# A change to a kernel

A Trainium2 kernel in Tile. Each change is traced through the code before it is run; then its result is given, and at the end why.

## The inputs

From the reference program:

~~~python
kernel_name = 'mk_adj_preln_d2_adj_256_1b63d0'
def setup_inputs(seed: int = 0):
    np.random.seed(seed)
    _w = jnp.asarray
    def _rec_inputs():
        import jax
        import jax.numpy as jnp
        _gk = jax.random.key(seed)
        x = -0.000929 + 1 * jax.random.normal(jax.random.fold_in(_gk, 1), (16, 1024, 256), jnp.float32)
        _w = (1.0 + jnp.arange(1024, dtype=jnp.float32)) ** -0.5
        _w = _w / _w.mean()
        _pij = jnp.clip(0.03125 * _w[:, None] * _w[None, :], 0.0, 1.0)
        _a = jax.random.uniform(jax.random.fold_in(_gk, 2), (16, 1024, 1024)) < _pij
        adj = _a.astype(jnp.int32)
        return x, adj
    x, adj = _rec_inputs()
    def _L0_gnn_setup():
        import jax, jax.numpy as jnp
        import numpy as np
        B, N, E, H = (2, 2048, 256, 4)
        DK = E // H
        key = jax.random.key(seed)
        ks = jax.random.split(key, 7)
        xav = lambda k, shape, fan_in, fan_out: jax.random.uniform(k, shape, minval=-1.0, maxval=1.0, dtype=jnp.float32) * np.sqrt(6.0 / (fan_in + fan_out))
        return {'node_embeddings': jax.random.normal(ks[0], (B, N, E), dtype=jnp.float32), 'adjacency_matrices': jax.random.randint(ks[1], (B, N, N), 0, 2, dtype=jnp.int32), 'Wq': xav(ks[2], (H, E, DK), E, DK), 'Wk': xav(ks[3], (H, E, DK), E, DK), 'Wv': xav(ks[4], (H, E, DK), E, DK), 'Wo': xav(ks[5], (E, E), E, E), 'bo': jnp.zeros((E,), dtype=jnp.float32)}
    _L0_gnn_all = _L0_gnn_setup()
    _L0_gnn_in = {k: v for k, v in _L0_gnn_all.items() if k in ('Wq', 'Wk', 'Wv', 'Wo', 'bo', )}
    del _L0_gnn_all
    def _L1_gnn_setup():
        import math
        import jax, jax.numpy as jnp
        import numpy as np
        B, N, E, H = (1, 4096, 256, 8)
        D = E // H
        key = jax.random.key(seed)
        ks = jax.random.split(key, 10)
        s = 1.0 / math.sqrt(E)
        return {'x': jax.random.normal(ks[0], (B, N, E), dtype=jnp.float32), 'adjacency': jax.random.randint(ks[1], (B, N, N), 0, 2, dtype=jnp.int32), 'Wq': jax.random.normal(ks[2], (E, E), dtype=jnp.float32) * s, 'bq': jnp.zeros((E,), dtype=jnp.float32), 'Wk': jax.random.normal(ks[3], (E, E), dtype=jnp.float32) * s, 'bk': jnp.zeros((E,), dtype=jnp.float32), 'Wv': jax.random.normal(ks[4], (E, E), dtype=jnp.float32) * s, 'bv': jnp.zeros((E,), dtype=jnp.float32), 'Wo': jax.random.normal(ks[5], (E, E), dtype=jnp.float32) * s, 'bo': jnp.zeros((E,), dtype=jnp.float32)}
    _L1_gnn_all = _L1_gnn_setup()
    _L1_gnn_in = {k: v for k, v in _L1_gnn_all.items() if k in ('Wq', 'bq', 'Wk', 'bk', 'Wv', 'bv', 'Wo', 'bo', )}
    del _L1_gnn_all
    return {
        "x": x,
        "adj": adj,
        "L0_gnn_Wq": _L0_gnn_in["Wq"],
        "L0_gnn_Wk": _L0_gnn_in["Wk"],
        "L0_gnn_Wv": _L0_gnn_in["Wv"],
        "L0_gnn_Wo": _L0_gnn_in["Wo"],
        "L0_gnn_bo": _L0_gnn_in["bo"],
        "L1_gnn_Wq": _L1_gnn_in["Wq"],
        "L1_gnn_bq": _L1_gnn_in["bq"],
        "L1_gnn_Wk": _L1_gnn_in["Wk"],
        "L1_gnn_bk": _L1_gnn_in["bk"],
        "L1_gnn_Wv": _L1_gnn_in["Wv"],
        "L1_gnn_bv": _L1_gnn_in["bv"],
        "L1_gnn_Wo": _L1_gnn_in["Wo"],
        "L1_gnn_bo": _L1_gnn_in["bo"],
    }
~~~

## The kernel

This version passes the check below.

~~~python
import math
from contextlib import ExitStack
import concourse.bass as bass
import concourse.tile as tile
from concourse import mybir
from concourse.bass import ts
from concourse.masks import make_identity
from concourse._compat import with_exitstack
F32 = mybir.dt.float32
BF16 = mybir.dt.bfloat16
I32 = mybir.dt.int32
F8 = mybir.dt.float8e4
AF = mybir.ActivationFunctionType
ALU = mybir.AluOpType
PSUM = bass.MemoryType.PSUM
P = 128
EPS = 1e-5
HEADS = (4, 8)
LEAD = 2
LARGE = ("k", "q", "values", "end_half")
COUNTS = ("count", "count_added")
SUM_MIN, SUM_MAX = 1e-15, 1e15
BIG = 1e20
MASKED = 1e30
MIN_INIT = 1e28
class Weights:
    pass
def load_weights(nc, const, a):
    w, loads = Weights(), []
    def mat(src, name):
        t = const.tile([P, 2, 256], F32, tag=name, name=name)
        loads.append((t, src.rearrange("(c p) f -> p c f", p=P)))
        return t
    def row(src, name):
        t = const.tile([P, 256], F32, tag=name, name=name)
        loads.append((t, src.partition_broadcast(P)))
        return t
    def col(src, name):
        t = const.tile([P, 2], F32, tag=name, name=name)
        loads.append((t, src.rearrange("(c p) -> p c", p=P)))
        return t
    w.k, w.q, w.v, w.o = [], [], [], []
    def mats(layer):
        for kind, of in (("k", w.k), ("q", w.q), ("v", w.v), ("o", w.o)):
            of.append(mat(a[f"w{kind}{layer}"], f"w{kind}{layer}"))
    mats(0)
    w.bo = [row(a["bo0"], "bo0"), row(a["bo1"], "bo1")]
    w.bq = col(a["bq1"], "bq1")
    w.bk = col(a["bk1"], "bk1")
    w.bv = col(a["bv1"], "bv1")
    mats(1)
    w.ident = const.tile([P, P], F32, tag="ident", name="ident")
    make_identity(nc, w.ident)
    w.ones = const.tile([P, 64], F32, tag="ones", name="ones")
    nc.gpsimd.memset(w.ones, 1.0)
    w.mhalf = const.tile([P, 4], F32, tag="mhalf", name="mhalf")
    nc.gpsimd.memset(w.mhalf, -0.5)
    return w, loads
def fast_program(ctx, tc, a, w, loads, chk):
    nc = tc.nc
    x, adj, out = a["x"], a["adj"], a["out"]
    B, N, E = x.shape
    NT = N // P
    QH = N // 512
    xp = ctx.enter_context(tc.tile_pool(name="xp", bufs=3))
    adjp = ctx.enter_context(tc.tile_pool(name="adjp", bufs=1))
    actp = ctx.enter_context(tc.tile_pool(name="actp", bufs=2))
    work = ctx.enter_context(tc.tile_pool(name="work", bufs=2))
    pp = ctx.enter_context(tc.tile_pool(name="pp", bufs=2))
    small = ctx.enter_context(tc.tile_pool(name="small", bufs=2))
    ps_s = ctx.enter_context(tc.tile_pool(name="ps_s", bufs=3, space=PSUM))
    ps_o = ctx.enter_context(tc.tile_pool(name="ps_o", bufs=1, space=PSUM))
    dram = ctx.enter_context(
        tc.tile_pool(name="dram", bufs=4, space=bass.MemoryType.DRAM)
    )
    nc.vector.memset(chk, 1.0)
    nc.scalar.activation(chk, chk, AF.Identity)
    def psum_pair(name):
        return ps_s.tile([P, 2, 512], F32, tag="ps_s", name=name)
    xs = {}
    def open_x(b, half):
        t = xp.tile([P, 4, E], F32, tag=f"x{half}", name=f"x_{b}_{half}")
        nc.sync.dma_start(t, x[b, ts(half, 512), :].rearrange("(t p) e -> p t e", p=P))
        xs[b, half] = t
    class Mask:
        def __init__(self, b):
            self.b, self.src, self.flipped, self.m = b, {}, {}, {}
        def load(self, t, at=None):
            if at is None:
                at = adjp.tile([P, N], BF16, tag="adj", name=f"adj_{self.b}_{t}")
            self.src[t] = at
            nc.gpsimd.dma_start(at, adj[self.b, ts(t, P), :])
        def flip(self, t, to=None):
            if to is None:
                to = adjp.tile([P, NT, P], BF16, tag="adjT", name=f"adjT_{self.b}_{t}")
            self.flipped[t] = to
            nc.sync.dma_start_transpose(to, self.src.pop(t))
        def put(self, t):
            qh = t // 4
            if t % 4 == 0:
                self.m[qh] = actp.tile(
                    [P, NT, 512], F8, tag="mask", bufs=5, name=f"mask_{self.b}_{qh}"
                )
            nc.scalar.activation(
                self.m[qh][:, :, ts(t % 4, P)], self.flipped.pop(t), AF.Identity,
                bias=w.mhalf[:, 0:1], saturate=False,
            )
        def second(self, u):
            m = self.m[u // 4][:, ts(u % 4, 2), :]
            nc.vector.tensor_scalar(
                m, m, -0.5, 0.5, op0=ALU.not_equal, op1=ALU.subtract, saturate=False
            )
    class Inputs:
        def __init__(self, b, layer):
            self.b, self.layer, self.n = b, layer, f"{b}_{layer}"
            self.hn, self.hT, self.mv, self.rstd, self.shift = {}, {}, {}, {}, {}
            self.qT = {}
        def stats(self, half, tiles=range(4)):
            n = f"{self.n}_{half}"
            if 0 in tiles:
                self.mv[half] = small.tile([P, 4, 2], F32, tag="mv", name=f"mv_{n}")
            mv = self.mv[half]
            for i in tiles:
                stats = small.tile(
                    [P, nc.vector.BN_STATS_DIM], F32, tag="stats", name=f"st_{n}_{i}"
                )
                nc.vector.bn_stats(stats, xs[self.b, half][:, i, :])
                nc.vector.bn_aggr(mv[:, i, :], stats)
            if 3 in tiles:
                ve = small.tile([P, 4], F32, tag="ve", name=f"ve_{n}")
                nc.vector.tensor_scalar_add(ve, mv[:, :, 1], EPS)
                self.rstd[half] = small.tile([P, 4], F32, tag="rstd", bufs=4, name=f"rstd_{n}")
                nc.gpsimd.tensor_tensor(self.rstd[half], ve, w.mhalf, ALU.pow)
                less = small.tile([P, 4], F32, tag="less", name=f"less_{n}")
                nc.vector.tensor_scalar_mul(less, mv[:, :, 0], -1.0)
                self.shift[half] = small.tile([P, 4], F32, tag="shift", bufs=4, name=f"shift_{n}")
                nc.gpsimd.tensor_mul(self.shift[half], less, self.rstd[half])
        def norm(self, half, tiles=range(4)):
            n = f"{self.n}_{half}"
            if 0 in tiles:
                self.hn[half] = work.tile([P, 4, E], F32, tag="hn", bufs=1, name=f"hn_{n}")
            for i in tiles:
                nc.scalar.activation(
                    self.hn[half][:, i, :], xs[self.b, half][:, i, :], AF.Relu,
                    bias=self.shift[half][:, i : i + 1], scale=self.rstd[half][:, i : i + 1],
                )
        def add_bias(self, half):
            rows = xs[self.b, half]
            nc.gpsimd.dma_start(
                rows, w.bo[self.layer].unsqueeze(1).to_broadcast([P, 4, E]), accum_op=ALU.add
            )
        def turn(self, half):
            hn = self.hn.pop(half)
            self.hT[half] = actp.tile([P, 2, 512], F32, tag="hT", name=f"hT_{self.n}_{half}")
            pt = psum_pair(f"ph_{self.n}_{half}")
            for c in range(2):
                for i in range(4):
                    nc.tensor.transpose(pt[:, c, ts(i, P)], hn[:, i, ts(c, P)], w.ident)
            nc.scalar.copy(self.hT[half], pt)
        def kq(self, half, is_q):
            if half == 0 and not is_q:
                self.kT = actp.tile([P, 2, N], F32, tag="kT", name=f"kT_{self.n}")
                self.v = actp.tile([P, NT, E], F32, tag="v", name=f"v_{self.n}")
            if is_q:
                to = self.qT[half] = actp.tile(
                    [P, 2, 512], F32, tag="qT", bufs=3, name=f"qT_{self.n}_{half}"
                )
            else:
                to = self.kT[:, :, ts(half, 512)]
            wt = w.q if is_q else w.k
            pq = psum_pair(f"pq_{self.n}_{half}_{int(is_q)}")
            for m in range(2):
                for c in range(2):
                    nc.tensor.matmul(
                        pq[:, m, :], wt[self.layer][:, c, ts(m, P)], self.hT[half][:, c, :],
                        start=(c == 0), stop=(c == 1),
                    )
            if self.layer == 0:
                if is_q:
                    nc.vector.tensor_copy(to, pq)
                else:
                    nc.scalar.copy(to, pq)
            else:
                for m in range(2):
                    if is_q:
                        nc.vector.tensor_scalar_add(to[:, m, :], pq[:, m, :], w.bq[:, m : m + 1])
                    else:
                        nc.scalar.activation(
                            to[:, m, :], pq[:, m, :], AF.Identity, bias=w.bk[:, m : m + 1]
                        )
        def k(self, half):
            self.kq(half, False)
        def q(self, half):
            self.kq(half, True)
        def values(self, half):
            pv = psum_pair(f"pv_{self.n}_{half}").rearrange("p a (t e) -> p (a t) e", e=E)
            for i in range(4):
                for c in range(2):
                    nc.tensor.matmul(
                        pv[:, i, :], self.hT[half][:, c, ts(i, P)], w.v[self.layer][:, c, :],
                        start=(c == 0), stop=(c == 1),
                    )
            nc.scalar.copy(self.v[:, ts(half, 4), :], pv)
    class Step:
        pass
    class Group:
        def __init__(self, inp, mask, qh, g, half):
            self.inp, self.mask, self.qh, self.g, self.half = inp, mask, qh, g, half
            self.layer = inp.layer
            self.D = E // HEADS[self.layer]
            self.per = P // self.D
            self.scale = 1.0 / math.sqrt(self.D)
            self.n = f"{inp.n}_{qh}_{g}"
            self.n_f = self.per * 512 // P
            self.last = qh == QH - 1 and g == 1
            self.hurry = False
            self.brief = self.last
        def steps(self):
            n_j = NT if self.layer else NT // 2
            for j in range(n_j):
                st = Step()
                st.gr, st.j, st.n, st.last = self, j, f"{self.n}_{j}", j == n_j - 1
                yield st
        def count(self, p, start, stop):
            if start:
                self.s = ps_o.tile([P, 512], F32, tag="pz", name=f"pz_{self.n}")
            for r in range(self.per):
                nc.tensor.matmul(
                    self.s[r * self.D : (r + 1) * self.D, :], w.ones[:, : self.D], p[:, r, :],
                    start=start, stop=stop,
                )
        def count_added(self):
            self.count(self.t, True, True)
        def copy_out(self):
            self.ob = work.tile([P, 512], F32, tag="o", name=f"o_{self.n}")
            nc.scalar.copy(self.ob, self.o)
        def lanes(self, t):
            return t.rearrange("r (c f) -> (r c) f", f=self.n_f)
        def spread(self):
            s = work.tile([P, 512], F32, tag="s", bufs=1, name=f"s_{self.n}")
            nc.scalar.copy(s, self.s)
            sd = dram.tile([self.per, 512], F32, tag=f"sd{self.layer}", name=f"sd_{self.n}")
            nc.sync.dma_start(sd, s.rearrange("(r d) q -> r d q", d=self.D)[:, 0, :])
            self.sn = small.tile([P, self.n_f], F32, tag="sn", name=f"sn_{self.n}")
            nc.sync.dma_start(self.sn, self.lanes(sd))
        def invert(self):
            vn = small.tile([P, self.n_f], F32, tag="vn", name=f"vn_{self.n}")
            nc.vector.reciprocal(vn, self.sn)
            vd = dram.tile([self.per, 512], F32, tag=f"vd{self.layer}", name=f"vd_{self.n}")
            nc.sync.dma_start(self.lanes(vd), vn)
            self.inv = work.tile([P, 512], F32, tag="inv", bufs=1, name=f"inv_{self.n}")
            for r in range(self.per):
                nc.sync.dma_start(
                    self.inv[r * self.D : (r + 1) * self.D, :], vd[r].partition_broadcast(self.D)
                )
        def test(self):
            c = chk[:, : self.n_f]
            for bound, op in ((SUM_MIN, ALU.is_ge), (SUM_MAX, ALU.is_le)):
                nc.vector.scalar_tensor_tensor(
                    out=c, in0=self.sn, scalar=bound, in1=c, op0=op, op1=ALU.mult
                )
        def normalize(self):
            if self.g == 0:
                self.half.cat = work.tile([P, 2, 512], F32, tag="cat", bufs=1, name=f"cat_{self.n}")
            nc.gpsimd.tensor_mul(self.half.cat[:, self.g, :], self.ob, self.inv)
        def finish(self):
            inp, qh = self.inp, self.qh
            inv = work.tile([P, 512], F32, tag="inv", bufs=1, name=f"inv_{self.n}")
            py = psum_pair(f"py_{self.n}").rearrange("p a (t e) -> p (a t) e", e=E)
            rows, cat = xs[inp.b, qh], self.half.cat
            dst = out[inp.b, ts(qh, 512), :].rearrange("(t p) e -> p t e", p=P)
            for h in range(2):
                q = ts(h, 256)
                nc.vector.reciprocal(inv[:, q], self.s[:, q])
                nc.vector.tensor_mul(cat[:, self.g, q], self.ob[:, q], inv[:, q])
                for i in (2 * h, 2 * h + 1):
                    for c in range(2):
                        nc.tensor.matmul(
                            py[:, i, :], cat[:, c, ts(i, P)], w.o[self.layer][:, c, :],
                            start=(c == 0), stop=(c == 1),
                        )
            for h in range(2):
                t = ts(h, 2)
                nc.vector.tensor_add(rows[:, t, :], py[:, t, :], rows[:, t, :])
                nc.sync.dma_start(dst[:, t, :], rows[:, t, :])
        def end_half(self):
            inp, qh = self.inp, self.qh
            py = psum_pair(f"py_{self.n}").rearrange("p a (t e) -> p (a t) e", e=E)
            for i in range(4):
                for c in range(2):
                    nc.tensor.matmul(
                        py[:, i, :], self.half.cat[:, c, ts(i, P)], w.o[self.layer][:, c, :],
                        start=(c == 0), stop=(c == 1),
                    )
            rows = xs[inp.b, qh]
            nc.vector.tensor_add(rows, py, rows)
            if self.layer:
                nc.sync.dma_start(
                    out[inp.b, ts(qh, 512), :].rearrange("(t p) e -> p t e", p=P), rows
                )
    def scores(st):
        gr = st.gr
        D = gr.D
        st.ps = [psum_pair(f"ps_{st.n}_{i}") for i in range(2)]
        st.blocks = []
        for i in range(4):
            r, kt = (i, st.j) if gr.layer else (i % 2, 2 * st.j + i // 2)
            st.blocks.append((r, kt))
            nc.tensor.matmul(
                st.ps[i // 2][:, i % 2, :],
                gr.inp.kT[r * D : (r + 1) * D, gr.g, ts(kt, P)],
                gr.inp.qT[gr.qh][r * D : (r + 1) * D, gr.g, :],
                start=True, stop=True,
            )
    def exponentials(st, between):
        gr = st.gr
        odd = st.j % 2
        st.p = pp.tile([P, 4, 512], F32, tag=f"p{odd}", bufs=2 if odd else 7, name=f"p_{st.n}")
        for i in range(2):
            half = st.p[:, ts(i, 2), :]
            kt = st.blocks[2 * i][1]
            nc.vector.scalar_tensor_tensor(
                out=half,
                in0=gr.mask.m[gr.qh][:, kt, :].unsqueeze(1).to_broadcast([P, 2, 512]),
                scalar=BIG, in1=st.ps[i], op0=ALU.mult, op1=ALU.min,
            )
            nc.scalar.activation(half, half, AF.Exp, scale=gr.scale)
            if i == 0:
                for f in between:
                    f()
    def weigh(st):
        gr = st.gr
        D = gr.D
        if st.j == 0:
            gr.o = ps_o.tile([P, 512], F32, tag="po", name=f"po_{gr.n}")
        for i, (r, kt) in enumerate(st.blocks):
            h = gr.g * gr.per + r
            nc.tensor.matmul(
                gr.o[r * D : (r + 1) * D, :], gr.inp.v[:, kt, h * D : (h + 1) * D],
                st.p[:, i, :], start=(kt == 0), stop=(kt == NT - 1),
            )
    def add_tiles(one, two):
        a, b = one.p[:, 0:2, :], one.p[:, 2:4, :]
        nc.vector.tensor_add(a, a, b)
        engine = nc.vector if one.j else nc.gpsimd
        engine.tensor_add(b, two.p[:, 0:2, :], two.p[:, 2:4, :])
        nc.gpsimd.tensor_add(a, a, b)
        if one.j:
            nc.gpsimd.tensor_add(a, a, one.gr.t)
        one.gr.t = a
    def layer_steps(inp, mask):
        steps = []
        for qh in range(QH):
            half = Step()
            for g in range(2):
                steps += Group(inp, mask, qh, g, half).steps()
        return steps
    class Stream:
        def __init__(self, steps):
            self.steps, self.due = steps, {}
        def large(self, i):
            return any(
                f.__name__ in LARGE for f, _ in self.due.get(i, [])
            )
        def later(self, i, f, *args):
            self.due.setdefault(i, []).append((f, args))
        def rank(self, entry):
            return entry[0].__name__ in ("turn", *LARGE)
        def run(self):
            steps = self.steps
            n = len(steps)
            waiting = []
            for i in range(n + LEAD):
                now = steps[i] if i < n else None
                if i >= LEAD:
                    waiting.append(steps[i - LEAD])
                if now:
                    scores(now)
                copies = []
                if i % 2 or not self.large(i):
                    for st in waiting:
                        weigh(st)
                    for st in waiting:
                        if st.gr.layer:
                            self.count_steps(i, st)
                        if st.last:
                            copies.append(st.gr.copy_out)
                            self.end_group(i, st.gr)
                    waiting = []
                due = self.due.pop(i, [])
                for f, args in due:
                    if f.__name__ in COUNTS:
                        f(*args)
                if now:
                    exponentials(now, copies)
                else:
                    for f in copies:
                        f()
                if i % 2 and 3 <= i <= n and steps[i - 2].gr.layer == 0:
                    add_tiles(steps[i - 3], steps[i - 2])
                for f, args in sorted(due, key=self.rank):
                    if f.__name__ not in COUNTS:
                        f(*args)
            while self.due:
                for f, args in self.due.pop(min(self.due)):
                    f(*args)
        def accumulate(self, one, two):
            nc.gpsimd.dma_start(one, two, accum_op=ALU.add)
        def count_steps(self, i, st):
            gr, j = st.gr, st.j
            if gr.hurry and j >= NT - 2:
                if st.last:
                    self.counted(i, gr)
                gr.count(st.p, False, st.last)
            elif j % 2:
                one = self.steps[i - LEAD - 1].p
                if not gr.brief and j == 7:
                    self.accumulate(gr.two, gr.one)
                nc.gpsimd.tensor_add(one, one, st.p)
                if gr.hurry:
                    self.later(i + 2, gr.count, one, j == 1, False)
                elif j == 1:
                    gr.one = one
                elif j == 3:
                    self.accumulate(one, gr.one)
                    gr.one = one
                    if gr.brief:
                        self.later(i + 6, gr.count, one, True, False)
                elif gr.brief:
                    self.later(i + (4 if j == 5 else 2), gr.count, one, False, st.last)
                elif j == 5:
                    gr.two = one
                else:
                    self.later(i + 3, self.accumulate, one, gr.two)
                    self.later(i + 8, gr.count, one, True, True)
        def counted(self, i, gr):
            for entry in [e for e in self.due.get(i, []) if e[0] == gr.count]:
                self.due[i].remove(entry)
                gr.count(*entry[1])
        def end_group(self, i, gr):
            if gr.hurry:
                for f in (gr.spread, gr.finish, gr.test):
                    self.later(i, f)
                return
            if gr.layer == 0:
                self.later(i + 4, gr.count_added)
                at = 4, 5, 7, 9
            else:
                at = (2, 4, 6, 9) if gr.brief else (8, 10, 12, 15)
            for k, f in zip(at, (gr.spread, gr.invert, gr.normalize)):
                self.later(i + k, f)
            self.later(i + at[1] + 1, gr.test)
            if gr.g == 1:
                self.later(i + at[3], gr.end_half)
    def open_w(n):
        for _ in range(n):
            t, src = loads.pop(0)
            nc.sync.dma_start(t, src)
    masks = [Mask(b) for b in range(B)]
    inputs = [[Inputs(b, layer) for b in range(B)] for layer in range(2)]
    mask, inp = masks[0], inputs[0][0]
    open_x(0, 0)
    stage = [pp.tile([P, 4, N], BF16, tag="p0", bufs=7, name=f"adj_0{i}") for i in range(4)]
    stage_t = pp.tile([P, 4, NT, P], BF16, tag="p1", bufs=2, name="adjT_0")
    def load(u):
        masks[u // NT].load(u % NT, stage[u // 4][:, u % 4, :])
    for u in range(4):
        load(u)
    open_w(3)
    open_x(0, 1)
    inp.stats(0)
    inp.norm(0)
    inp.stats(1)
    inp.turn(0)
    def flip(u):
        masks[u // NT].flip(u % NT, stage_t[:, u, :, :] if u < 4 else None)
    def put(u):
        masks[u // NT].put(u % NT)
    flip(0)
    flip(1)
    open_w(1)
    inp.k(0)
    inp.norm(1)
    for u in range(4, NT):
        load(u)
    inp.q(0)
    inp.turn(1)
    put(0)
    put(1)
    inp.values(0)
    flip(2)
    open_x(1, 0)
    flip(3)
    open_w(5)
    open_x(1, 1)
    inp.k(1)
    put(2)
    put(3)
    inp.q(1)
    inp.values(1)
    open_w(len(loads))
    for half in range(QH):
        inp.add_bias(half)
    def bias_of_v():
        pb = psum_pair("pb")[:, 0, :E]
        for c in range(2):
            nc.tensor.matmul(
                pb, w.bv[:, c : c + 1].to_broadcast([P, P]), w.o[1][:, c, :],
                start=(c == 0), stop=(c == 1),
            )
        nc.vector.tensor_add(w.bo[1], pb, w.bo[1])
    steps = layer_steps(inputs[0][0], masks[0])
    first, second = {0: 0}, {}
    for b in range(B):
        if b + 1 < B:
            first[b + 1] = len(steps)
            steps += layer_steps(inputs[0][b + 1], masks[b + 1])
        second[b] = len(steps)
        steps += layer_steps(inputs[1][b], masks[b])
    for st in steps[-2 * NT :]:
        st.gr.brief = True
    steps[-1].gr.hurry = True
    stream = Stream(steps)
    later = stream.later
    def norms(inp, half, *at):
        for i, f in zip(at, (inp.stats, inp.stats, inp.norm, inp.norm)):
            later(i, f, half, (0, 1) if i in (at[0], at[2]) else (2, 3))
        later(at[3] + 1, inp.add_bias, half)
    def half_inputs(inp, half, *at):
        for i, f in zip(at, (inp.turn, inp.k, inp.q, inp.values)):
            later(i, f, half)
    for u in range(4, 2 * NT):
        if u >= NT:
            later(u - 7, load, u)
        later(u - 4, flip, u)
        later(u - 3, put, u)
    later(9, bias_of_v)
    norms(inputs[0][1], 0, 0, 1, 3, 4)
    half_inputs(inputs[0][1], 0, 5, 6, 8, 10)
    norms(inputs[0][1], 1, 3, 4, 6, 7)
    half_inputs(inputs[0][1], 1, 11, 12, 14, 16)
    for b in range(B - 1):
        mine, a, c = inputs[1][b], first[b + 1], second[b]
        if b == 0:
            norms(mine, 0, a + 3, a + 4, a + 6, a + 7)
            half_inputs(mine, 0, a + 9, a + 10, a + 12, a + 14)
            norms(mine, 1, a + 11, a + 12, a + 14, a + 15)
            half_inputs(mine, 1, c + 1, c + 3, c + 6, c + 4)
            for u in range(NT):
                later(a + 4 + u, masks[b].second, u)
        else:
            norms(mine, 0, a - 15, a - 14, a - 12, a - 11)
            half_inputs(mine, 0, a - 9, a + 2, a + 4, a + 6)
            norms(mine, 1, a - 11, a - 10, a - 8, a - 7)
            half_inputs(mine, 1, a - 3, a + 8, c, a + 12)
        for i, u in zip((2, 4, 8, 10, 12, 16, 20, 26), range(NT)):
            later(c + i, masks[b + 1].second, u)
        if b + 2 < B:
            other, mask = inputs[0][b + 2], masks[b + 2]
            later(a + 1, open_x, b + 2, 0)
            later(a + 11, open_x, b + 2, 1)
            if b == 0:
                norms(other, 0, a + 8, a + 9, a + 10, a + 11)
                half_inputs(other, 0, a + 13, c + 8, c + 12, c + 10)
            else:
                norms(other, 0, a + 11, a + 12, a + 13, a + 15)
                half_inputs(other, 0, c + 1, c + 4, c + 8, c + 12)
            norms(other, 1, c + 1, c + 2, c + 3, c + 5)
            half_inputs(other, 1, c + (13 if b == 0 else 7), c + 16, c + 20, c + 26)
            for i, t in zip((7, 12, 17, 22, 33, 37, 41, 45), range(NT)):
                later(a + i - 5 + (t > 4), mask.load, t)
                later(a + i - 2, mask.flip, t)
                later(a + i, mask.put, t)
        else:
            last, e = inputs[1][b + 1], c + 32
            norms(last, 0, c + 3, c + 4, c + 6, c + 7)
            half_inputs(last, 0, c + 9, c + 12, c + 16, c + 20)
            norms(last, 1, c + 11, c + 12, c + 14, c + 15)
            half_inputs(last, 1, c + 17, c + 24, e + 6, e + 4)
    stream.run()
def verdict(ctx, tc, w, chk):
    nc = tc.nc
    work = ctx.enter_context(tc.tile_pool(name="vwork", bufs=1))
    ps = ctx.enter_context(tc.tile_pool(name="vps", bufs=1, space=PSUM))
    row = work.tile([P, 1], F32, tag="row", name="row")
    nc.vector.tensor_reduce(row, chk, mybir.AxisListType.X, ALU.min)
    tot = ps.tile([1, 1], F32, tag="tot", name="tot")
    nc.tensor.matmul(tot, row, w.ones[:, 0:1], start=True, stop=True)
    bad = work.tile([1, 1], I32, tag="bad", name="bad")
    nc.vector.tensor_scalar(bad, tot, -1.0, float(P), op0=ALU.mult, op1=ALU.add)
    return bad
def careful_program(ctx, tc, a, w):
    nc = tc.nc
    x, adj, out = a["x"], a["adj"], a["out"]
    B, N, E = x.shape
    NT = N // P
    actp = ctx.enter_context(tc.tile_pool(name="cact", bufs=1))
    work = ctx.enter_context(tc.tile_pool(name="cwork", bufs=2))
    small = ctx.enter_context(tc.tile_pool(name="csmall", bufs=4))
    ps_s = ctx.enter_context(tc.tile_pool(name="cps_s", bufs=2, space=PSUM))
    ps_t = ctx.enter_context(tc.tile_pool(name="cps_t", bufs=2, space=PSUM))
    ps_o = ctx.enter_context(tc.tile_pool(name="cps_o", bufs=1, space=PSUM))
    def layer_of(b, layer, xt):
        H = HEADS[layer]
        D = E // H
        per = P // D
        scale = 1.0 / math.sqrt(D)
        hT = actp.tile([P, 2, N], F32, tag="hT", name=f"c_hT_{layer}")
        qT = actp.tile([P, 2, N], F32, tag="qT", name=f"c_qT_{layer}")
        kT = actp.tile([P, 2, N], F32, tag="kT", name=f"c_kT_{layer}")
        v = actp.tile([P, NT, E], F32, tag="v", name=f"c_v_{layer}")
        for t in range(NT):
            n = f"c_{layer}_{t}"
            stats = small.tile([P, nc.vector.BN_STATS_DIM], F32, tag="stats", name=f"st_{n}")
            nc.vector.bn_stats(stats, xt[:, t, :])
            mv = small.tile([P, 2], F32, tag="mv", name=f"mv_{n}")
            nc.vector.bn_aggr(mv, stats)
            ve = small.tile([P, 1], F32, tag="ve", name=f"ve_{n}")
            nc.vector.tensor_scalar_add(ve, mv[:, 1:2], EPS)
            rstd = small.tile([P, 1], F32, tag="rstd", name=f"rstd_{n}")
            nc.gpsimd.tensor_tensor(rstd, ve, w.mhalf[:, 0:1], ALU.pow)
            hn = work.tile([P, E], F32, tag="hn", name=f"hn_{n}")
            nc.vector.tensor_scalar(
                hn, xt[:, t, :], mv[:, 0:1], rstd, op0=ALU.subtract, op1=ALU.mult
            )
            pt = ps_t.tile([P, 2, P], F32, tag="t", name=f"pht_{n}")
            for c in range(2):
                nc.tensor.transpose(pt[:, c, :], hn[:, ts(c, P)], w.ident)
            nc.vector.tensor_scalar_max(hT[:, :, ts(t, P)], pt, 0.0)
        for t in range(NT):
            pv = ps_t.tile([P, E], F32, tag="t", name=f"c_pv_{layer}_{t}")
            for c in range(2):
                nc.tensor.matmul(
                    pv, hT[:, c, ts(t, P)], w.v[layer][:, c, :], start=(c == 0), stop=(c == 1)
                )
            nc.scalar.copy(v[:, t, :], pv)
        for half in range(N // 512):
            for m in range(2):
                for wt, dst in ((w.k[layer], kT), (w.q[layer], qT)):
                    is_q = dst is qT
                    pq = ps_t.tile(
                        [P, 512], F32, tag="t", name=f"c_pq_{layer}_{half}_{m}_{int(is_q)}"
                    )
                    for c in range(2):
                        nc.tensor.matmul(
                            pq, wt[:, c, ts(m, P)], hT[:, c, ts(half, 512)],
                            start=(c == 0), stop=(c == 1),
                        )
                    to = dst[:, m, ts(half, 512)]
                    if layer == 0:
                        nc.vector.tensor_scalar_mul(to, pq, -1.0 if is_q else 1.0)
                    elif is_q:
                        nc.vector.tensor_scalar(
                            to, pq, w.bq[:, m : m + 1], -1.0, op0=ALU.add, op1=ALU.mult
                        )
                    else:
                        nc.vector.tensor_scalar_add(to, pq, w.bk[:, m : m + 1])
        for t in range(NT):
            n = f"c_{layer}_{t}"
            ad = work.tile([P, N], I32, tag="ad", name=f"ad_{n}")
            nc.sync.dma_start(ad, adj[b, ts(t, P), :])
            mask = work.tile([P, N], F32, tag="mask", name=f"mask_{n}")
            nc.gpsimd.tensor_scalar(
                mask, ad, 0.0, MASKED,
                op0=ALU.is_le if layer == 0 else ALU.is_equal, op1=ALU.mult,
            )
            low = small.tile([P, H], F32, tag="low", name=f"low_{n}")
            tot = small.tile([P, H], F32, tag="tot", name=f"tot_{n}")
            o = ps_o.tile([P, H, D], F32, tag="o", name=f"po_{n}")
            for h in range(H):
                c, r0 = h // per, (h % per) * D
                s = ps_s.tile([P, N], F32, tag="s", name=f"ps_{n}_{h}")
                for half in range(N // 512):
                    nc.tensor.matmul(
                        s[:, ts(half, 512)], qT[r0 : r0 + D, c, ts(t, P)],
                        kT[r0 : r0 + D, c, ts(half, 512)], start=True, stop=True,
                    )
                sm = work.tile([P, N], F32, tag="sm", name=f"sm_{n}_{h}")
                nc.vector.tensor_tensor_reduce(
                    out=sm, in0=s, in1=mask, scale=scale, scalar=MIN_INIT,
                    op0=ALU.add, op1=ALU.min, accum_out=low[:, h : h + 1],
                )
                p = work.tile([P, N], F32, tag="p", name=f"p_{n}_{h}")
                nc.scalar.activation(
                    p, sm, AF.Exp, bias=low[:, h : h + 1], scale=-1.0,
                    accum_out=tot[:, h : h + 1],
                )
                for q in range(2):
                    pt = ps_t.tile([P, 4, P], F32, tag="t", name=f"ppt_{n}_{h}_{q}")
                    for k in range(4):
                        nc.tensor.transpose(pt[:, k, :], p[:, ts(4 * q + k, P)], w.ident)
                    sb = work.tile([P, 4, P], F32, tag="pT", name=f"pT_{n}_{h}_{q}")
                    nc.vector.tensor_copy(sb, pt)
                    for k in range(4):
                        kt = 4 * q + k
                        nc.tensor.matmul(
                            o[:, h, :], sb[:, k, :], v[:, kt, h * D : (h + 1) * D],
                            start=(kt == 0), stop=(kt == NT - 1),
                        )
            inv = small.tile([P, H], F32, tag="inv", name=f"inv_{n}")
            nc.vector.reciprocal(inv, tot)
            cat = work.tile([P, E], F32, tag="cat", name=f"cat_{n}")
            nc.vector.tensor_tensor(
                cat.rearrange("p (h d) -> p h d", h=H), o,
                inv.unsqueeze(2).to_broadcast([P, H, D]), ALU.mult,
            )
            pt = ps_t.tile([P, 2, P], F32, tag="t", name=f"pct_{n}")
            for c in range(2):
                nc.tensor.transpose(pt[:, c, :], cat[:, ts(c, P)], w.ident)
            catT = work.tile([P, 2, P], F32, tag="catT", name=f"catT_{n}")
            nc.vector.tensor_copy(catT, pt)
            py = ps_t.tile([P, E], F32, tag="t", name=f"py_{n}")
            for c in range(2):
                nc.tensor.matmul(
                    py, catT[:, c, :], w.o[layer][:, c, :], start=(c == 0), stop=(c == 1)
                )
            y = work.tile([P, E], F32, tag="y", name=f"y_{n}")
            nc.vector.tensor_add(y, py, w.bo[layer])
            nc.vector.tensor_add(xt[:, t, :], xt[:, t, :], y)
    with tc.For_i(0, B, 1) as b:
        xt = actp.tile([P, NT, E], F32, tag="x", name="c_x")
        nc.sync.dma_start(xt, x[b, :, :].rearrange("(t p) e -> p t e", p=P))
        for layer in range(2):
            layer_of(b, layer, xt)
        nc.sync.dma_start(out[b, :, :].rearrange("(t p) e -> p t e", p=P), xt)
@with_exitstack
def kernel_body(
    ctx: ExitStack,
    tc: tile.TileContext,
    x: bass.AP,
    adj: bass.AP,
    wq0: bass.AP,
    wk0: bass.AP,
    wv0: bass.AP,
    wo0: bass.AP,
    bo0: bass.AP,
    wq1: bass.AP,
    bq1: bass.AP,
    wk1: bass.AP,
    bk1: bass.AP,
    wv1: bass.AP,
    bv1: bass.AP,
    wo1: bass.AP,
    bo1: bass.AP,
    out: bass.AP,
):
    nc = tc.nc
    a = dict(
        x=x, adj=adj, wq0=wq0, wk0=wk0, wv0=wv0, wo0=wo0, bo0=bo0, wq1=wq1, bq1=bq1,
        wk1=wk1, bk1=bk1, wv1=wv1, bv1=bv1, wo1=wo1, bo1=bo1, out=out,
    )
    B = x.shape[0]
    const = ctx.enter_context(tc.tile_pool(name="const", bufs=1))
    w, loads = load_weights(nc, const, a)
    chk = const.tile([P, 16], F32, tag="chk", name="chk")
    with ExitStack() as fast, tc.manual_schedule():
        fast_program(fast, tc, a, w, loads, chk)
    bad = verdict(ctx, tc, w, chk)
    flag = nc.values_load(bad[0:1, 0:1], min_val=0, max_val=P)
    with tc.If(flag > 0):
        with ExitStack() as careful:
            careful_program(careful, tc, a, w)
_OUT = ((16, 1024, 256), "float32")
def kernel(**inputs):
    import numpy as _np
    import concourse.bacc as _bacc
    import concourse.tile as _tile
    from concourse import mybir as _mybir
    from concourse.bass_utils import run_bass_kernel_spmd as _run
    def given(name):
        return _np.asarray(inputs[name])
    def heads_last(w):
        return w.transpose(1, 0, 2).reshape(w.shape[1], -1)
    laid = {
        "x": given("x"),
        "adj": given("adj"),
        "wq0": heads_last(given("L0_gnn_Wq")),
        "wk0": heads_last(given("L0_gnn_Wk")),
        "wv0": heads_last(given("L0_gnn_Wv")),
        "wo0": given("L0_gnn_Wo").T,
        "bo0": given("L0_gnn_bo"),
        "wq1": given("L1_gnn_Wq").T,
        "bq1": given("L1_gnn_bq"),
        "wk1": given("L1_gnn_Wk").T,
        "bk1": given("L1_gnn_bk"),
        "wv1": given("L1_gnn_Wv").T,
        "bv1": given("L1_gnn_bv"),
        "wo1": given("L1_gnn_Wo").T,
        "bo1": given("L1_gnn_bo"),
    }
    nc = _bacc.Bacc("TRN2", target_bir_lowering=False, num_devices=1)
    arrays, args = {}, []
    for name, a in laid.items():
        a = _np.ascontiguousarray(a)
        arrays[f"in_{name}_dram"] = a
        args.append(
            nc.dram_tensor(
                f"in_{name}_dram", a.shape, _mybir.dt.from_np(a.dtype), kind="ExternalInput"
            ).ap()
        )
    shape, dtype = _OUT
    args.append(
        nc.dram_tensor(
            "out_0_dram", shape, _mybir.dt.from_np(_np.dtype(dtype)), kind="ExternalOutput"
        ).ap()
    )
    with _tile.TileContext(nc) as tc:
        kernel_body(tc, *args)
    r = _run(nc, [arrays], core_ids=[0])
    return r.results[0]["out_0_dram"]
~~~

## The check

Each version is built for the chip and then run in the instruction-level simulator with its race detector on. The run must end, and the outputs must be finite and agree with the reference within bounds. A version can fail by a data race, a semaphore race, a deadlock, NaN or inf, wrong values, a read of memory that it has not written, or a refusal by the build. The simulator fills memory that was never written with NaN and refuses most reads of bytes that still belong to an earlier tile. Tile gives a tile its slot at its first write; tiles of one tag take their slots in the order in which the code first writes them, while other ready work may be reordered; a deadlock over slots is found when the kernel is built.

## Change 1, to the kernel above

~~~diff
--- before.py
+++ after.py
@@ -122,18 +122,18 @@
             mv = self.mv[half]
             for i in tiles:
                 stats = small.tile(
-                    [P, nc.vector.BN_STATS_DIM], F32, tag="stats", name=f"st_{n}_{i}"
+                    [P, nc.vector.BN_STATS_DIM], F32, tag="stats", bufs=1, name=f"st_{n}_{i}"
                 )
                 nc.vector.bn_stats(stats, xs[self.b, half][:, i, :])
                 nc.vector.bn_aggr(mv[:, i, :], stats)
             if 3 in tiles:
-                ve = small.tile([P, 4], F32, tag="ve", name=f"ve_{n}")
+                ve = small.tile([P, 4], F32, bufs=1, tag="ve", name=f"ve_{n}")
                 nc.vector.tensor_scalar_add(ve, mv[:, :, 1], EPS)
-                self.rstd[half] = small.tile([P, 4], F32, tag="rstd", bufs=4, name=f"rstd_{n}")
+                self.rstd[half] = small.tile([P, 4], F32, tag="rstd", bufs=3, name=f"rstd_{n}")
                 nc.gpsimd.tensor_tensor(self.rstd[half], ve, w.mhalf, ALU.pow)
-                less = small.tile([P, 4], F32, tag="less", name=f"less_{n}")
+                less = small.tile([P, 4], F32, bufs=1, tag="less", name=f"less_{n}")
                 nc.vector.tensor_scalar_mul(less, mv[:, :, 0], -1.0)
-                self.shift[half] = small.tile([P, 4], F32, tag="shift", bufs=4, name=f"shift_{n}")
+                self.shift[half] = small.tile([P, 4], F32, tag="shift", bufs=3, name=f"shift_{n}")
                 nc.gpsimd.tensor_mul(self.shift[half], less, self.rstd[half])
         def norm(self, half, tiles=range(4)):
             n = f"{self.n}_{half}"
@@ -188,6 +188,13 @@
                         nc.scalar.activation(
                             to[:, m, :], pq[:, m, :], AF.Identity, bias=w.bk[:, m : m + 1]
                         )
+        def test(self):
+            for k in range(self.sums.shape[1] // 32):
+                for bound, op in ((SUM_MIN, ALU.is_ge), (SUM_MAX, ALU.is_le)):
+                    nc.vector.scalar_tensor_tensor(
+                        out=chk, in0=self.sums[:, ts(k, 32)], scalar=bound, in1=chk,
+                        op0=op, op1=ALU.mult,
+                    )
         def k(self, half):
             self.kq(half, False)
         def q(self, half):
@@ -232,8 +239,9 @@
         def count_added(self):
             self.count(self.t, True, True)
         def copy_out(self):
-            self.ob = work.tile([P, 512], F32, tag="o", name=f"o_{self.n}")
-            nc.scalar.copy(self.ob, self.o)
+            if self.g == 0:
+                self.half.cat = work.tile([P, 2, 512], F32, tag="cat", name=f"cat_{self.n}")
+            nc.scalar.copy(self.half.cat[:, self.g, :], self.o)
         def lanes(self, t):
             return t.rearrange("r (c f) -> (r c) f", f=self.n_f)
         def spread(self):
@@ -241,10 +249,15 @@
             nc.scalar.copy(s, self.s)
             sd = dram.tile([self.per, 512], F32, tag=f"sd{self.layer}", name=f"sd_{self.n}")
             nc.sync.dma_start(sd, s.rearrange("(r d) q -> r d q", d=self.D)[:, 0, :])
-            self.sn = small.tile([P, self.n_f], F32, tag="sn", name=f"sn_{self.n}")
+            inp, k = self.inp, 2 * self.qh + self.g
+            if k == 0:
+                inp.sums = small.tile(
+                    [P, 4 * self.n_f], F32, tag=f"sums{self.layer}", bufs=1, name=f"sums_{inp.n}"
+                )
+            self.sn = inp.sums[:, k * self.n_f : (k + 1) * self.n_f]
             nc.sync.dma_start(self.sn, self.lanes(sd))
         def invert(self):
-            vn = small.tile([P, self.n_f], F32, tag="vn", name=f"vn_{self.n}")
+            vn = small.tile([P, self.n_f], F32, tag="vn", bufs=1, name=f"vn_{self.n}")
             nc.vector.reciprocal(vn, self.sn)
             vd = dram.tile([self.per, 512], F32, tag=f"vd{self.layer}", name=f"vd_{self.n}")
             nc.sync.dma_start(self.lanes(vd), vn)
@@ -253,16 +266,9 @@
                 nc.sync.dma_start(
                     self.inv[r * self.D : (r + 1) * self.D, :], vd[r].partition_broadcast(self.D)
                 )
-        def test(self):
-            c = chk[:, : self.n_f]
-            for bound, op in ((SUM_MIN, ALU.is_ge), (SUM_MAX, ALU.is_le)):
-                nc.vector.scalar_tensor_tensor(
-                    out=c, in0=self.sn, scalar=bound, in1=c, op0=op, op1=ALU.mult
-                )
         def normalize(self):
-            if self.g == 0:
-                self.half.cat = work.tile([P, 2, 512], F32, tag="cat", bufs=1, name=f"cat_{self.n}")
-            nc.gpsimd.tensor_mul(self.half.cat[:, self.g, :], self.ob, self.inv)
+            o = self.half.cat[:, self.g, :]
+            nc.gpsimd.tensor_mul(o, o, self.inv)
         def finish(self):
             inp, qh = self.inp, self.qh
             inv = work.tile([P, 512], F32, tag="inv", bufs=1, name=f"inv_{self.n}")
@@ -272,7 +278,7 @@
             for h in range(2):
                 q = ts(h, 256)
                 nc.vector.reciprocal(inv[:, q], self.s[:, q])
-                nc.vector.tensor_mul(cat[:, self.g, q], self.ob[:, q], inv[:, q])
+                nc.vector.tensor_mul(cat[:, self.g, q], cat[:, self.g, q], inv[:, q])
                 for i in (2 * h, 2 * h + 1):
                     for c in range(2):
                         nc.tensor.matmul(
@@ -439,17 +445,18 @@
                 gr.count(*entry[1])
         def end_group(self, i, gr):
             if gr.hurry:
-                for f in (gr.spread, gr.finish, gr.test):
+                for f in (gr.spread, gr.finish, gr.inp.test):
                     self.later(i, f)
                 return
             if gr.layer == 0:
                 self.later(i + 4, gr.count_added)
-                at = 4, 5, 7, 9
+                at = 4, 6, 8, 11
             else:
-                at = (2, 4, 6, 9) if gr.brief else (8, 10, 12, 15)
+                at = (2, 5, 8, 11) if gr.brief else (8, 10, 13, 17)
             for k, f in zip(at, (gr.spread, gr.invert, gr.normalize)):
                 self.later(i + k, f)
-            self.later(i + at[1] + 1, gr.test)
+            if gr.last:
+                self.later(i + (7 if gr.layer or gr.inp.b == 0 else 37), gr.inp.test)
             if gr.g == 1:
                 self.later(i + at[3], gr.end_half)
     def open_w(n):
@@ -542,41 +549,43 @@
     for b in range(B - 1):
         mine, a, c = inputs[1][b], first[b + 1], second[b]
         if b == 0:
-            norms(mine, 0, a + 3, a + 4, a + 6, a + 7)
-            half_inputs(mine, 0, a + 9, a + 10, a + 12, a + 14)
-            norms(mine, 1, a + 11, a + 12, a + 14, a + 15)
+            norms(mine, 0, a + 5, a + 6, a + 8, a + 9)
+            half_inputs(mine, 0, a + 11, a + 12, a + 14, a + 14)
+            norms(mine, 1, a + 13, a + 14, a + 15, c)
             half_inputs(mine, 1, c + 1, c + 3, c + 6, c + 4)
-            for u in range(NT):
-                later(a + 4 + u, masks[b].second, u)
         else:
             norms(mine, 0, a - 15, a - 14, a - 12, a - 11)
-            half_inputs(mine, 0, a - 9, a + 2, a + 4, a + 6)
+            half_inputs(mine, 0, a - 9, a, a + 4, a + 6)
             norms(mine, 1, a - 11, a - 10, a - 8, a - 7)
-            half_inputs(mine, 1, a - 3, a + 8, c, a + 12)
-        for i, u in zip((2, 4, 8, 10, 12, 16, 20, 26), range(NT)):
-            later(c + i, masks[b + 1].second, u)
+            half_inputs(mine, 1, a - 3, a + 8, c, a + 10)
+        for i, u in zip((2, 4, 6, 8, 10, 11, 12, 14), range(NT)):
+            later(a + i, masks[b].second, u)
         if b + 2 < B:
             other, mask = inputs[0][b + 2], masks[b + 2]
             later(a + 1, open_x, b + 2, 0)
             later(a + 11, open_x, b + 2, 1)
             if b == 0:
-                norms(other, 0, a + 8, a + 9, a + 10, a + 11)
-                half_inputs(other, 0, a + 13, c + 8, c + 12, c + 10)
+                norms(other, 0, a + 14, a + 15, c + 2, c + 3)
+                half_inputs(other, 0, c + 5, c + 8, c + 10, c + 14)
+                norms(other, 1, c + 3, c + 4, c + 6, c + 7)
+                half_inputs(other, 1, c + 9, c + 16, c + 20, c + 26)
             else:
                 norms(other, 0, a + 11, a + 12, a + 13, a + 15)
-                half_inputs(other, 0, c + 1, c + 4, c + 8, c + 12)
-            norms(other, 1, c + 1, c + 2, c + 3, c + 5)
-            half_inputs(other, 1, c + (13 if b == 0 else 7), c + 16, c + 20, c + 26)
+                half_inputs(other, 0, c + 1, c + 6, c + 8, c + 10)
+                norms(other, 1, c + 1, c + 2, c + 3, c + 5)
+                half_inputs(other, 1, c + 7, c + 16, c + 20, c + 26)
             for i, t in zip((7, 12, 17, 22, 33, 37, 41, 45), range(NT)):
                 later(a + i - 5 + (t > 4), mask.load, t)
                 later(a + i - 2, mask.flip, t)
                 later(a + i, mask.put, t)
         else:
             last, e = inputs[1][b + 1], c + 32
-            norms(last, 0, c + 3, c + 4, c + 6, c + 7)
-            half_inputs(last, 0, c + 9, c + 12, c + 16, c + 20)
-            norms(last, 1, c + 11, c + 12, c + 14, c + 15)
-            half_inputs(last, 1, c + 17, c + 24, e + 6, e + 4)
+            norms(last, 0, c + 5, c + 6, c + 8, c + 9)
+            half_inputs(last, 0, c + 11, c + 14, c + 16, c + 20)
+            norms(last, 1, c + 13, c + 14, c + 16, c + 17)
+            half_inputs(last, 1, c + 19, c + 24, e + 6, e + 4)
+            for u in range(NT):
+                later(c + 8 + 2 * u, masks[b + 1].second, u)
     stream.run()
 def verdict(ctx, tc, w, chk):
     nc = tc.nc
@@ -752,7 +761,7 @@
     B = x.shape[0]
     const = ctx.enter_context(tc.tile_pool(name="const", bufs=1))
     w, loads = load_weights(nc, const, a)
-    chk = const.tile([P, 16], F32, tag="chk", name="chk")
+    chk = const.tile([P, 32], F32, tag="chk", name="chk")
     with ExitStack() as fast, tc.manual_schedule():
         fast_program(fast, tc, a, w, loads, chk)
     bad = verdict(ctx, tc, w, chk)
~~~

### Trace

1. Hunks in order.
- `stats`: tags `stats`, `ve`, `less` go to one slot, `rstd` and `shift` from four to three.
- `Inputs.test` is new and reads `self.sums` in slices of 32 columns, with `chk` as in1 and out.
- `copy_out` writes `half.cat` directly. Tag `o` is gone, and `cat` takes the pool's 2 slots.
- `spread` DMAs the sums into a slice of `sums{layer}`, one slot each. `vn` goes to one slot.
- `Group.test` is removed. `normalize` and `finish` multiply inside `cat`.
- `end_group`: new offsets, and the test runs once per (batch, layer).
- Schedule of `norms`, `half_inputs` and `second` shifted.
- `chk` grows from 16 to 32 columns.

2. Space. Per partition in the old code: const matrices 16384 and biases 2048; xp 6 x 4096 = 24576; adjp 4096; actp 20480 + 8192 + 16384 + 16384 + 12288 = 73728; work 4096 + 4096 + 2048 + 2048 + 4096 = 16384; pp 9 x 8192 = 73728. That is 210944. Ident, ones, columns, mhalf and chk add about 960, and the small pool about 768 with 32-byte slots: 212672. After: `o` plus `cat` was 4096 + 4096 and is now 2 x 4096, unchanged. Sums add 128 + 256, chk adds 64, sn gives back 128, and the reduced tags about 224: net +96, so 212768. The SBUF page of the Trainium skill gives about 208 KiB usable, 212992. It fits.

3. Step numbers, for the timing. NT = 8, so layer 0 has 4 groups x 4 = 16 steps and layer 1 has 4 x 8 = 32. Thus first[0] = 0, first[1] = 16, second[0] = 32, first[2] = 64, second[1] = 80, with period 48 after that. Each group's last step is odd, so it is weighed at s + 2, an odd index, and `if i % 2 or not self.large(i)` never delays it. A group ending at step s calls `end_group` with i = s + 2.

4. Are `sums` complete before the test, and free before the next tile? Layer 0 of batch 0: the last group ends at i = 17, spreads at 21, inverts at 23, tests at 24. Batch 1's first group ends at 21 and spreads at 25, which first writes the new `sums0` tile. 24 precedes 25. For b >= 1 the test is at a + 17 + 37 = a + 54, and the next first spread at a + 48 + 5 + 4 = a + 57. Layer 1: last group at c + 33, brief, spread c + 35, invert c + 38, test c + 40; the next layer-1 first spread is at earliest c + 49. Slices: n_f = 8 gives 32 columns, one trip; n_f = 16 gives 64, two trips. All four slices are written under `inp.sums`. In the hurry group spread comes before the test. Closed.

5. `inv`, one slot. Layer 0: invert +6, normalize +8, next invert +10. Layer 1 non-brief then brief: group 2 ends at c + 25 and normalizes at c + 38, while group 3 ends at c + 33 and inverts at c + 38 too. The due list is sorted stably and the normalize was entered earlier, so it comes first. In the last batch group 1 normalizes at c + 30 and brief group 2 inverts at c + 30, same order. `finish` at c + 33 comes after group 2's normalize at c + 33. Closed by `sorted(due, key=self.rank)`.

6. `cat`, two slots, first written at copy_out of g = 0. Layer 0 halves: written a + 5 and a + 13, `end_half` at a + 20 and a + 28. Batch 1 starts at 21 and 29, after 20 and 28. Layer 1: written c + 9 and c + 25, released at c + 34 and c + 44; the next layer 0 (a = c + 32) writes at c + 37 and c + 45. Each write follows the release. The in-place GpSimd multiply has both operands in SBUF, which is legal. Closed.

7. `hn`, one slot, b = 0: norm of mine half 0 at a + 8 and a + 9, turn a + 11; half 1 norm a + 15 and a + 16, turn a + 17; other norm c + 2, c + 3, turn c + 5; then c + 6, c + 7, turn c + 9. Never two open. `kT` for b >= 1 is now first written at a; the slot's holder, layer 1 of b - 1, has its last scores at a - 1. `v` at a + 6, its holder's last weigh at a + 1. Mask `second` at a + 2 to a + 14 follows layer 0 of b (ended by a) and precedes c. For the last batch c + 8 to c + 22 lies before e = c + 32. Closed.

8. `end_half` moved later; what does its lateness hold? It adds into `rows = xs[inp.b, qh]` and, for layer 1, issues `nc.sync.dma_start(out...)` from rows. The x tiles have tags `x0`, `x1` with 3 slots. Batches 0 and 1 are loaded at the start, batch 2 at 17 and 27, and batch 3 takes the slots of batch 0. `later(a + 1, open_x, b + 2, 0)` with b = 1 is index 65. Batch 0's layer 1 starts at c = 32; the group qh = 0, g = 1 ends at i = 49 and is not brief, since `self.brief = self.last`. Its at[3] is now 17, so `end_half` is at 66; with the old 15 it was 64. Thus x_3_0 is first written at 65, before the last reader of x_0_0 is even issued at 66.

9. Same question for half 1: `open_x` at a + 11 = 75. The brief last group ends at 32 + 33 = 65, and at[3] is now 11, so `end_half` is at 76; the old 9 gave 74. It is again one index too early. `open_x` was not moved in this diff.

10. Does that block? `open_x` is a DMA on the sync queue and needs x_0_0 released, which needs the output DMA of `end_half`. That DMA is on the same sync queue, issued after it, with the steps under `tc.manual_schedule()`. In program order the load waits for a store that stands behind it: a cycle. If other ready work could move ahead, nothing needed by `end_half` depends on x_3_0 and the cycle would dissolve. How `manual_schedule` treats this is not in the printed lines. Its name, and every reuse checked above (`inv` in order inside one index, `cat`, `hn`, `sums`, each written just after its release), suggest the written order is kept.

11. Remaining: `chk` is [P, 32] and `verdict` reduces over all of it; the memset covers it. `finish` reads `cat` for g = 0 after its normalize at c + 33. The last `end_half` at c + 34 is drained after the loop, in order. No further fault.

12. Weighing: numerics and space hold. The fault met first is the reuse of the x slots, at indices 65 and 75, where the first write of a new tile precedes the old tile's last use by one index. In kept order this should be a deadlock over slots found at build. The remaining doubt is whether the scheduler may pull `end_half` forward.

Verdict before the run: it deadlocks (chance of passing: 17 in 100).

### Result

The version deadlocked.

~~~text
DeadlockException: Deadlock detected!
Tile x_3_0_2156 (needed by I-2157, InstDMACopy from kernel.py::83) is waiting for a slot of tag 'x0' of pool 'xp' (bufs=3); all of that tag's slots are held by x_0_0_111, x_1_0_237, x_2_0_788.
Tile s_0_1_1_1_2233 (needed by I-2234, InstTensorCopy from kernel.py::249) is waiting for a slot of tag 's' of pool 'work' (bufs=1); all of that tag's slots are held by s_0_1_1_0_2158.
Tile ps_2_0_0_1_1_0_2258 (needed by I-2260, InstMatmult from kernel.py::315) is waiting for a slot of tag 'ps_s' of pool 'ps_s' (bufs=3); all of that tag's slots are held by pq_1_1_0_1_2251, ps_2_0_0_1_0_0_2238, ps_2_0_0_1_0_1_2239.
If the tiles on a line above must be live at the same time, raise bufs= for their tag or give some of them another tag.
  line 816, in kernel: with _tile.TileContext(nc) as tc:
~~~

## Trying a fix

Steps 8 to 10 found this: x_3_0, needed by the DMA at line 83, waits at index 65 on tag 'x0', held by x_0_0, x_1_0 and x_2_0, while x_0_0's last `end_half` stands at 66. The 's' and 'ps_s' lines are likely follow-on waits. Half 1 has the same slip, 75 against 76.

~~~diff
--- before.py
+++ after.py
@@ -563,6 +563,6 @@
         if b + 2 < B:
             other, mask = inputs[0][b + 2], masks[b + 2]
-            later(a + 1, open_x, b + 2, 0)
-            later(a + 11, open_x, b + 2, 1)
+            later(a + 3, open_x, b + 2, 0)
+            later(a + 13, open_x, b + 2, 1)
             if b == 0:
                 norms(other, 0, a + 14, a + 15, c + 2, c + 3)
~~~

For b = 1 the loads now stand at 67 and 77, behind the stores at 66 and 76; the distance of 48 repeats for later batches. One index less would fail, because `rank` puts `open_x` ahead of `end_half`. First reads come at 75 and 81, and for b = 0 at 30 and 35. No space is added. `hT`, `qT`, `kT`, `v`, `cat` and mask slots recount clean; a hidden fault elsewhere in the schedule is the remaining risk. Chance of passing: 89 in 100.

The patched version passed the check.

The run confirms that the two shifted loads let the version build and agree with the reference in the simulator; the patched version was not run on a chip. The patch cures the fault. It gives up two indices of lead for each load, also for b = 0, where the third slot is still free and no delay was needed. No run tested the `a + 13` line alone, so its need rests on the recount.

## Why change 1 failed

Under a schedule that keeps the written order, with all three slots of its tag held and the load on the same queue as the old tile's final store, the first write of a new x tile must come after the oldest tile's last `end_half`, output DMA included. Both the load and that output DMA are on the sync queue, so a load written first waits for a store that stands behind it. The message reports that all three slots of tag `x0` are held, one of them by x_0_0; the code's index arithmetic gives the order. Before the change the layer-1 offsets 15 and 9 put `end_half` one index ahead of each load, so the old distances were just enough.

On a chip. The build stops while the instructions are being ordered, so no program exists and nothing reaches a chip.

The trace in hindsight. Steps 8 and 9 decided it, and their index arithmetic holds. Step 10 rested on an unprinted line, the behaviour of `manual_schedule`, and inferred from its name and from the reuses checked in steps 4 to 7 that written order is kept. The result agrees with that: `end_half` was not pulled ahead of the load. The trace did not follow the block on to `s` and `ps_s`. The half 1 inversion of step 9 does not appear in the message; the patched version moves that load too, and no run shows it failing by itself.

To carry over. When a change delays the last use of a tile in a hand-ordered schedule, recompute the index at which the next tile of that tag is first written. With all slots held and the load on the same queue as the old tile's final store, as here, the load must come after that store. On another queue the load may be written earlier and wait, provided that nothing which the old tile's last use depends on waits behind it.
